# Causal rotary attention, layer norms and ternary feed-forward over eight batches

A Trainium2 kernel in raw Bass, and a series of changes to it. Each change is traced through the code, then its result is given.

Each engine runs `run`, which traces `iteration` for a priming pass (-1), batches 0 to 7 and a draining pass (8); one pass overlaps the feed-forward part of the previous batch, the attention of this batch and the projections of the next. Most matrix operands are kept as two float16 halves: the Scalar engine writes the high half, for activations from PSUM, and the Vector engine subtracts it to form the low half. Three `gen` banks rotate among projections and transposes and three `score` banks among score and maximum passes, while `pv` and `down` hold attention outputs and the second feed-forward product. `claim` and `claim_score` make the Tensor engine wait until the use three back has been drained, counted by `g_drained` and `s_drained`. All ordering between engines comes from semaphores whose counts accumulate over the batches.

## The inputs

The reference program's inputs, by name, type and shape:

~~~text
L0_attn_x: float32 [8, 512, 512]
L0_attn_w_attn: float32 [512, 1536]
L0_attn_b_attn: float32 [1536]
L0_attn_w_proj: float32 [512, 512]
L0_attn_b_proj: float32 [512]
L0_ffn_w_fc: float32 [2048, 512]
L0_ffn_w_proj: float32 [512, 2048]
~~~

## The kernel

This version passes the check below. Parts that the changes do not touch are left out, as marked.

~~~python
import numpy as np
from contextlib import ExitStack
import concourse.bass as bass
from concourse import mybir
BATCHES, T, E, HEADS = 8, 512, 512, 16
HD = E // HEADS
F = 4 * E
PARTS = 128
TB = T // PARTS
EC = E // PARTS
FC = F // PARTS
VW = 2 * HD + 1
THETA = 10000.0
W_UP = 16.0
S_UP = W_UP * W_UP
ROW_UP = 2.0 ** 15
P_LIFT = 12 * float(np.log(2.0))
BIAS_UP = 16.0
ATTN_SCALE = float(E) ** -0.5
PROJ_K = ATTN_SCALE / S_UP
P_UP = 1.0 / (PROJ_K * BIAS_UP)
EPS_LN, EPS_BIT = 1e-5, 1e-6
NEG = -1.0e30
QK_AT = {1: (0, 0), 2: (0, 1), 3: (1, 0), 4: (1, 1), 7: (2, 0), 8: (2, 1), 11: (3, 0), 12: (3, 1)}
DOWN_AT = {0: [(1, 0)], 5: [(1, 1), (1, 2)], 6: [(1, 3)], 9: [(2, 0), (2, 1)], 10: [(2, 2), (2, 3)],
           13: [(3, 0), (3, 1)], 14: [(3, 2), (3, 3)]}
FINAL_AT = {8: 1, 12: 2}
SQUARES_AT = 6
FINISH_AT = {6: 0, 9: 1, 13: 2}
FIRST_MAX = {8: 0, 11: 1, 12: 2}
PAIRS = FC // 2
PAIRS_BEFORE = PAIRS // 2
MAGNITUDE_AT = {4: 3, 7: 0, 8: 1, 11: 2}
PIECE_ORDER = tuple(MAGNITUDE_AT.values())
PAIR_AT = {0: 4, 2: 5, 5: 6, 7: 7}
PAIR2_AT = {h: PAIRS + h - 4 for h in range(4, 4 + PAIRS)}
STEP_MAX = {8: 0, 9: 1, 10: 2, 11: 3, 12: 4, 13: 5}
LATE_MAX = len(STEP_MAX)
EARLY = LATE_MAX + 1
MAX_AT = {0: 7, 2: 8, 3: 9, 5: 10, 7: 11, 8: 12, 9: 13, 11: 14, 12: 15}
SHIFT_AT = 15
X_AT = {8: 0, 10: 1, 12: 2, 15: 3}
X_NORM_AT = 6
CONSTS = 13
# ... lines 45 to 62 left out
N_FIRST = len(general_plan(False, False, True, False))
N_SETUP = len(general_plan(False, True, True, True))
N_USUAL = len(general_plan(True, True, True, False))
N_NO_NEXT = len(general_plan(True, True, False, False))
AFTER_O = N_USUAL - 1 - general_plan(True, True, True, False)["oT", 3]
# ... lines 68 to 75 left out
def score_base(j):
    return 0 if isinstance(j, int) and j < 0 else 3 * EARLY + 3 * (2 * HEADS - len(STEP_MAX)) * j
# ... lines 78 to 83 left out
def general_bank(j, k):
    at = general_base(j) if isinstance(j, int) else N_FIRST + N_SETUP
    return (at + k) % 3
assert N_USUAL % 3 == 0 and len(FIRST_MAX) + PAIRS_BEFORE == EARLY
def need(eng, semaphore, count):
    if not isinstance(count, int) or count > 0:
        eng.wait_ge(semaphore, count)
def build(nc, x, w_attn, b_attn, w_proj, b_proj, w_fc, w_down, rope, out):
    f32, f16, bf16 = mybir.dt.float32, mybir.dt.float16, mybir.dt.bfloat16
    ALU = mybir.AluOpType
    ACT = mybir.ActivationFunctionType
    AX = mybir.AxisListType
    HI, LO = 0, 1
    x_v = x.rearrange("(r p) e -> p r e", p=PARTS)
    out_v = out.rearrange("(r p) e -> r p e", p=PARTS)
    with ExitStack() as ctx:
        def sb(name, shape, dt):
            return ctx.enter_context(nc.sbuf_tensor(name, shape, dt))
        def sem(name):
            return ctx.enter_context(nc.semaphore(name))
# ... lines 104 to 117 left out
        mask_b = sb("mask_b", [PARTS, PARTS], bf16)
        mask_rows = sb("mask_rows", [PARTS, T], f32)
        mhalf = sb("mhalf", [PARTS, TB], f32)
        qk = sb("qk", [PARTS, 2, HEADS, T], f16)
        v_sb = sb("v_sb", [PARTS, TB, HEADS, VW], f16)
        qkn = sb("qkn", [PARTS, 2, 4, T], f16)
        hT = sb("hT", [PARTS, 2, FC, T], f16)
        xT = sb("xT", [PARTS, 2, EC, T], f16)
        x2T = sb("x2T", [PARTS, 2, EC, T], f16)
        xo = sb("xo", [PARTS, TB, E], f32)
        xn = sb("xn", [PARTS, 2, E], f32)
        x1 = sb("x1", [PARTS, TB, E], f32)
        probs = sb("probs", [PARTS, 2, 2, 1280], f16)
        acc = sb("acc", [PARTS, T], f32)
        acc_add = sb("acc_add", [PARTS, T], f32)
        oA = sb("oA", [PARTS, 2, TB, HD], f32)
        r_sum = sb("r_sum", [PARTS, 2, TB], f32)
        mx = sb("mx", [PARTS, PARTS], f32)
        m_f = sb("m_f", [HEADS * TB, PARTS], f32)
        m_half = sb("m_half", [HEADS * TB, 2, PARTS], f16)
        bn = sb("bn", [PARTS, 4, TB, 6], f32)
        mv = sb("mv", [PARTS, 4, TB, 2], f32)
        veps = sb("veps", [PARTS, 4, TB], f32)
        negm = sb("negm", [PARTS, 4, TB], f32)
        rstd = sb("rstd", [PARTS, 4, TB], f32)
        shift = sb("shift", [PARTS, 4, TB], f32)
        h_negm = sb("h_negm", [PARTS, TB], f32)
        h_msq = sb("h_msq", [PARTS, TB], f32)
        h_var = sb("h_var", [PARTS, TB], f32)
        e_fin = sb("e_fin", [PARTS, TB], f32)
        wait_copy = sb("wait_copy", [PARTS, 1], f32)
        gs = sb("gs", [PARTS, 2 * EC], f32)
# ... lines 150 to 155 left out
        PIECES = EC
# ... lines 157 to 173 left out
        score = [ctx.enter_context(nc.psum_tensor(f"score{i}", [PARTS, 512], f32)) for i in range(3)]
        gen = [ctx.enter_context(nc.psum_tensor(f"gen{i}", [PARTS, 512], f32)) for i in range(3)]
        pv = ctx.enter_context(nc.psum_tensor("pv", [PARTS, 512], f32))
        down = ctx.enter_context(nc.psum_tensor("down", [PARTS, 512], f32))
        SQ_STEPS = 3 * FC
        H_SUM, H_SQ = 264, 268
# ... lines 180 to 211 left out
        ln_pow = [sem(f"ln_pow{i}") for i in range(4)]
        ln_ready = [sem(f"ln_ready{i}") for i in range(4)]
        sq_step, out_ready = sem("sq_step"), sem("out_ready")
        signs = down[:, :].bitcast(f16)
        def block_at(s, tb):
            if s == tb:
                return PARTS * s
            return 512 + (PARTS * (tb - 1) if s == 0 else 384 if s == 2 else 512 + PARTS * (tb - 2))
        SCORE_W = (512, 512, 256)
        usual = (True, True, True, False)
        first = [(-1, False, False, True, False), (0, False, True, True, True), (1, *usual)]
        last = [(BATCHES - 1, True, True, False, False), (BATCHES, True, False, False, False)]
        def run(eng, iteration):
            for j, *what in first:
                iteration(j, *what)
            for j in range(2, BATCHES - 1):
                iteration(j, *usual)
            for j, *what in last:
                iteration(j, *what)
        block = ctx.enter_context(nc.Block())
        @block.sync
        def _(sp):
            sp.dma_start(xo[:, :, :], x_v[:, 0:TB, :]).then_inc(x_in, 16)
            wa_v = w_attn.rearrange("(c p) n -> p c n", p=PARTS)
            sp.dma_start(rope_sb.unsqueeze(1), rope.partition_broadcast(PARTS)).then_inc(rope_in, 16)
            sp.dma_start(wa_in[:, :, 2 * E:3 * E], wa_v[:, :, 2 * E:3 * E]).then_inc(wv_in, 16)
            for c in range(EC):
                sp.dma_start(wa_in[:, c, 0:2 * E], wa_v[:, c, 0:2 * E]).then_inc(wqk_in[c], 16)
            sp.wait_ge(rows_zero, 1)
            for p in (0, 32):
                sp.dma_start(vb_in[p:p + 1, :], b_attn[:, 2 * E:3 * E]).then_inc(rows_in, 16)
                sp.dma_start(pb_in[p:p + 1, :], b_proj[:, :]).then_inc(rows_in, 16)
            sp.dma_start(b_row, b_attn[:, 0:2 * E]).then_inc(rows_in, 16)
            sp.dma_start(x1[:, :, :], w_proj.rearrange("(c p) n -> p c n", p=PARTS)).then_inc(wp_in, 16)
            for i in PIECE_ORDER:
                if i < PIECES - 1:
                    sp.wait_ge(w_low, 2 + i + 2)
                per = FC // PIECES
                sp.dma_start(stage[:, len_piece * i:len_piece * (i + 1)].rearrange("p (u d) -> p u d", u=per),
                             w_fc.rearrange("(u p) d -> p u d", p=PARTS)[:, per * i:per * (i + 1), :]
                             ).then_inc(wfc_in[i], 16)
            sp.wait_ge(w_ready, 2)
            sp.dma_start(qk[96:98, 1, :, :], t16[96:98, 0, :].unsqueeze(1).to_broadcast([2, HEADS, T])
                         ).then_inc(k_rows, 16)
            def iteration(j, prev, here, nxt, setup):
                G, g0 = general_plan(prev, here, nxt, setup), general_base(j)
                S, s0 = score_plan(here, nxt), score_base(j)
                if nxt and here:
                    row = TB * (j + 1) if isinstance(j, int) else sp.snap(TB * (j + 1))
                    need(sp, xn_ready, TB * (j + 1))
                    if not setup:
                        sp.wait_ge(g_full, g0 - AFTER_O)
                    sp.dma_start(xo[:, :, :], x_v[:, bass.ds(row, TB), :]).then_inc(x_in, 16)
                def load_down(i):
                    sp.wait_ge(tern_ready, FC // PIECES * (i + 1))
                    sp.dma_start(stage[:, len_piece * i:len_piece * (i + 1)], w_down[PARTS * i:PARTS * (i + 1), :]
                                 ).then_inc(wdown_in[i], 16)
                if setup:
                    for i in range(PIECES - 1):
                        load_down(i)
                if here:
                    sp.wait_ge(g_drained, g0 + G["shift", 0] + 1)
                    for half in (HI, LO):
                        sp.dma_start(qk[96 + half:97 + half, 0, :, :].rearrange("o h (b t) -> o (h b) t", b=TB),
                                     m_half[:, half, :]).then_inc(shift_rows, 16)
                if setup:
                    load_down(PIECES - 1)
                def store(tb):
                    row = TB * (j - 1) + tb if isinstance(j, int) else sp.snap(TB * (j - 1) + tb)
                    sp.wait_ge(out_ready, TB * (j - 1) + tb + 1)
                    sp.dma_start(out_v[bass.ds(row, 1), :, :].rearrange("r p e -> p (r e)"), xn[:, tb % 2, :]
                                 ).then_inc(stored[tb % 2], 16)
                def stack(g):
                    if here:
                        n = max(4 * g + 3, max(h for h, what in QK_AT.items() if what[0] == g) + 2)
                        sp.wait_ge(s_full, s0 + S["scores", n] + 3)
                    else:
                        sp.wait_ge(g_drained, g0 + G["qk", (g, 1)] + 1)
                    for i in range(4):
                        src = qkn[HD * i:HD * (i + 1), g % 2, :, :]
                        head = qk[:, :, 4 * g + i, :]
                        sp.dma_start(head[0:32, :, :], src[:, 1:3, :]).then_inc(stacked[g], 16)
                        sp.dma_start(head[32:64, :, :], src[:, 0:3:2, :]).then_inc(stacked[g], 16)
                        sp.dma_start(head[64:96, :, :], src[:, 1:4:2, :]).then_inc(stacked[g], 16)
                for g in range(4):
                    if g == 3 and here:
                        if prev:
                            sp.wait_ge(down_full, TB * j)
                        if setup:
                            sp.wait_ge(tern_ready, 2 * FC)
                        row = TB * j if isinstance(j, int) else sp.snap(TB * j)
                        sp.dma_start(xres, x_v[:, bass.ds(row, TB), :]).then_inc(xres_in, 16)
                    if nxt:
                        stack(g)
                    if prev:
                        for tb in ((), (0, 1), (2,), (3,))[g]:
                            store(tb)
            run(sp, iteration)
            for half in stored:
                sp.wait_ge(half, 16 * 2 * BATCHES)
        @block.tensor
        def _(pe):
# ... lines 314 to 337 left out
            def iteration(j, prev, here, nxt, setup):
                G, g0 = general_plan(prev, here, nxt, setup), general_base(j)
                S, s0 = score_plan(here, nxt), score_base(j)
                def claim(name, n):
                    k = G[name, n]
                    need(pe, g_drained, g0 + k - 2)
                    return gen[general_bank(j, k)]
                def drained(name, n):
                    pe.wait_ge(g_drained, g0 + G[name, n] + 1)
                def claim_score(use, i):
                    need(pe, s_drained, s0 + S[use] + i - 2)
                    return score[i]
                def turn(bank, block):
                    for c in range(EC):
                        mm = nc.tensor.transpose(bank[:, PARTS * c:PARTS * (c + 1)], block(c), ident32[:, :])
                    return mm
                def products(bank, pairs, start=True, stop=True):
                    for n, (a, b) in enumerate(pairs):
                        mm = nc.tensor.matmul(bank[:, :], a, b, start=(start and n == 0),
                                              stop=(stop and n == len(pairs) - 1))
                    return mm
# ... lines 359 to 376 left out
                def square_sums():
                    pe.wait_ge(sq_step, SQ_STEPS * j if here else SQ_STEPS * (j - 1) + FC - 1)
                    for tb in range(TB):
                        mm = nc.tensor.matmul(pv[:, H_SQ + tb:H_SQ + tb + 1], acc[:, PARTS * tb:PARTS * (tb + 1)],
                                              ones32[:, 0:1], start=True, stop=True)
                    mm.then_inc(hsq_full, 1)
                def ffn_down(tb, part):
# ... lines 384 to 391 left out
                    if part == 3:
                        mm.then_inc(down_full, 1)
                def max_pass(u, ahead=0, in_general=False):
                    if u % 4 == 0:
                        pe.wait_ge(stacked[u // 4], 192 * (j + ahead + 1))
# ... lines 397 to 409 left out
                def scores(h):
                    def part(bank, at, s, t0, t1, start):
                        return nc.tensor.matmul(bank[:, at:at + t1 - t0], qk[0:98, 1, h, PARTS * s:PARTS * (s + 1)],
                                                qk[0:98, 0, h, t0:t1], start=start, stop=True, skip_group_check=True)
# ... lines 414 to 424 left out
                    part(bank, 0, 0, PARTS, T, True)
                    part(bank, 384, 2, 3 * PARTS, T, False).then_inc(s_full, 1)
                    bank = claim_score(("scores", h), 2)
                    part(bank, 0, 1, 2 * PARTS, T, True).then_inc(s_full, 1)
# ... lines 429 to 437 left out
                                mm = nc.tensor.matmul(pv[:, VW * tb:VW * (tb + 1)],
                                                      probs[:, h % 2, half, at:at + PARTS], v_sb[:, s, h, :],
                                                      start=(s == 0 and half == HI), stop=(s == tb and half == LO))
                    mm.then_inc(pv_full, 1)
                def x_turn(tb):
                    pe.wait_ge(xn_ready, TB * (j + 1) + tb + 1)
                    bank = claim("xT", tb)
                    turn(bank, lambda c: xn[:, tb % 2, PARTS * c:PARTS * (c + 1)]).then_inc(g_full, 1)
                def values(tb):
                    if not here and tb == 0:
                        drained("xT", 3)
                    bank = claim("v", tb)
                    rows = slice(PARTS * tb, PARTS * (tb + 1))
                    cols = slice(2 * E, 3 * E)
                    products(bank, [(xT[:, a, c, rows], wa[:, b, c, cols]) for c in range(EC)
                                    for a, b in ((HI, HI), (HI, LO), (LO, HI))] + [(lift[:, :], v_bias[:, :])]
                             ).then_inc(g_full, 1)
                def queries_keys(g, which):
                    if (g, which) == (0, 0) and here:
                        drained("xT", 3)
                    bank = claim("qk", (g, which))
                    cols = slice(E * which + PARTS * g, E * which + PARTS * (g + 1))
                    products(bank, [(wa[:, a, c, cols], xT[:, b, c, :]) for c in range(EC)
                                    for a, b in ((HI, HI), (HI, LO), (LO, HI))]).then_inc(g_full, 1)
                def o_turn(tb):
                    if tb == 0:
                        pe.wait_ge(o_ready, HEADS * (j + 1))
                    bank = claim("oT", tb)
                    turn(bank, lambda c: xo[:, tb, PARTS * c:PARTS * (c + 1)]).then_inc(g_full, 1)
                def project(tb):
                    if setup and tb == 0:
                        pe.wait_ge(w_ready, 3)
                    pe.wait_ge(oT_hi, TB * j + tb + 1)
                    bank = claim("proj", tb)
                    products(bank, [(lift[:, :], p_bias[:, :])] + [(oT[:, tb % 2, HI, c, :], wp[:, b, c, :])
                                                                  for c in range(EC) for b in (HI, LO)], stop=False)
                    drained("oT", tb)
                    products(bank, [(oT[:, tb % 2, LO, c, :], wp[:, HI, c, :]) for c in range(EC)], start=False
                             ).then_inc(g_full, 1)
                def x2_turn(tb):
                    pe.wait_ge(xn2_ready, TB * j + tb + 1)
                    bank = claim("x2T", tb)
                    turn(bank, lambda c: xn[:, tb % 2, PARTS * c:PARTS * (c + 1)]).then_inc(g_full, 1)
                for u in range(FC):
                    if here and u == SHIFT_AT:
                        pe.wait_ge(s_drained, s0 + S["max", HEADS - 1] + 3)
                        bank = claim("shift", 0)
                        nc.tensor.transpose(bank[:, 0:PARTS], mx[:, :], ident32[:, :]).then_inc(g_full, 1)
                    if here and u == 0:
                        max_pass(MAX_AT[0])
                    if prev:
# ... lines 489 to 497 left out
                    if nxt and u in X_AT:
                        x_turn(X_AT[u])
                if prev:
                    ffn_down(0, 0)
                    ffn_down(0, 1)
                    hidden_sums(FC - 2)
                    hidden_sums(FC - 1)
                if here:
                    scores(0)
                if prev:
                    ffn_down(0, 2)
                    ffn_down(0, 3)
                    if not here:
                        square_sums()
                if nxt and not here:
                    pe.wait_ge(w_low, 2)
                    for tb in range(TB):
                        values(tb)
                    pe.wait_ge(w_low, 2 + EC)
                for h in range(HEADS):
                    if nxt and h in QK_AT:
                        queries_keys(*QK_AT[h])
                        if not here and QK_AT[h] == (0, 0):
                            bias_columns()
                        if not here and h in FIRST_MAX:
                            max_pass(FIRST_MAX[h], 1)
                        if not here and QK_AT[h] == (3, 1):
                            gamma_total(0)
                    pieces = DOWN_AT.get(h, ()) if prev else ()
                    if h:
                        for tb, part in pieces:
                            ffn_down(tb, part)
                    if here:
                        if h + 1 < HEADS:
# ... lines 532 to 576 left out
        def _(act):
            def high(out, in_, bias=None, scale=1.0):
                if bias is None:
                    return nc.scalar.activation(out, in_, ACT.Copy, scale=scale)
                return nc.scalar.activation(out, in_, ACT.Identity, bias=bias, scale=scale)
            def iteration(j, prev, here, nxt, setup):
                G, g0 = general_plan(prev, here, nxt, setup), general_base(j)
                S, s0 = score_plan(here, nxt), score_base(j)
                def filled(name, n):
                    k = G[name, n]
                    act.wait_ge(g_full, g0 + k + 1)
                    return gen[general_bank(j, k)]
                def blocks(bank, n=PARTS):
                    return bank[:, :].rearrange("p (c t) -> p c t", t=n)
# ... lines 591 to 601 left out
                def normalise(tb):
                    nc.scalar.activation(xn[:, tb % 2, :], xo[:, tb, :], ACT.Identity, bias=shift[:, LX, tb:tb + 1],
                                         scale=rstd[:, LX, tb:tb + 1]).then_inc(xn_ready, 1)
                def x_turned(tb):
                    high(xT[:, HI, :, PARTS * tb:PARTS * (tb + 1)], blocks(filled("xT", tb))).then_inc(xT_hi, 1)
                def values(tb):
                    bank = filled("v", tb)
                    if here and tb == 0:
                        act.wait_ge(pv_full, HEADS * (j + 1))
                    high(v_sb[:, tb, :, 0:HD], blocks(bank, HD)).then_inc(v_hi, 1)
                def queries_keys(g, which):
                    bank = filled("qk", (g, which))
                    if not here and (g, which) == (0, 0):
                        act.wait_ge(w_ready, 2)
                    if which == 0:
                        need(act, stacked[(g - 2) % 4], 192 * (j + 1 + (1 if g >= 2 else 0)))
                    high(qkn[:, g % 2, 1 + which, :], bank[:, :], bias=qk_bias[:, EC * which + g:EC * which + g + 1]
                         ).then_inc(qk_hi, 1)
# ... lines 620 to 626 left out
                def final(tb):
                    act.wait_ge(ln_ready[LF], TB * (j - 1) + tb + 1)
                    nc.scalar.activation(xn[:, tb % 2, :], xn[:, tb % 2, :], ACT.Identity, bias=shift[:, LF, tb:tb + 1],
                                         scale=rstd[:, LF, tb:tb + 1]).then_inc(fin_ready, 1)
                def o_turned(tb):
                    high(oT[:, tb % 2, HI, :, :], blocks(filled("oT", tb))).then_inc(oT_hi, 1)
                def copy_y(tb):
                    bank = filled("proj", tb)
                    need(act, x1_ready, TB * j + tb - 1)
                    nc.scalar.activation(y_sb[:, tb % 2, :], bank[:, :], ACT.Copy).then_inc(y_copied, 1)
# ... lines 637 to 648 left out
                def x2_turned(tb):
                    high(x2T[:, HI, :, PARTS * tb:PARTS * (tb + 1)], blocks(filled("x2T", tb))).then_inc(x2T_hi, 1)
# ... lines 651 to 753 left out
        def _(dve):
            V = nc.vector
            def low(out, whole, hi):
                return V.tensor_tensor(out, whole, hi, ALU.subtract)
# ... lines 758 to 761 left out
            def rotation(c):
                cos2 = rope_sb[:, 0:E].unsqueeze(1).to_broadcast([PARTS, 2, E])
                dve.wait_ge(wqk_in[c], 16)
                if c >= 2:
                    dve.wait_ge(w_low, 2 + c - 1)
                V.tensor_tensor(rot1[:, c % 2, :].rearrange("p (a e) -> p a e", a=2),
                                wa_in[:, c, 0:2 * E].rearrange("p (a e) -> p a e", a=2), cos2, ALU.mult
                                ).then_inc(rot_step, 1)
            def rotated_low(c):
                dve.wait_ge(wqk_hi, c + 1)
                V.scalar_tensor_tensor(out=wa[:, LO, c, 0:2 * E], in0=rot1[:, c % 2, :], scalar=W_UP,
                                       in1=wa[:, HI, c, 0:2 * E], op0=ALU.mult, op1=ALU.subtract).then_inc(w_low, 1)
            def value_weights():
                dve.wait_ge(wv_hi, 1)
                for c in range(EC):
                    last_op = V.scalar_tensor_tensor(out=wa[:, LO, c, 2 * E:3 * E], in0=wa_in[:, c, 2 * E:3 * E],
                                                     scalar=W_UP, in1=wa[:, HI, c, 2 * E:3 * E],
                                                     op0=ALU.mult, op1=ALU.subtract)
                last_op.then_inc(w_low, 1)
                dve.wait_ge(rows_in, 80)
                V.tensor_copy(v_bias[:, :], vb_in).then_inc(bias_step, 1)
                V.tensor_scalar(p_bias[:, :], pb_in, P_UP, None, ALU.mult).then_inc(bias_step, 1)
                dve.wait_ge(bias_step, 2)
                low(v_bias[32:33, :], vb_in[32:33, :], v_bias[32:33, :]).then_inc(w_low, 1)
                c_row = rope_sb[0:1, 0:E].unsqueeze(1).to_broadcast([1, 2, E])
                V.tensor_tensor(b_r1.rearrange("p (a e) -> p a e", a=2), b_row.rearrange("p (a e) -> p a e", a=2),
                                c_row, ALU.mult).then_inc(bias_step, 1)
                V.scalar_tensor_tensor(out=p_bias[32:33, :], in0=pb_in[32:33, :], scalar=P_UP,
                                       in1=p_bias[32:33, :], op0=ALU.mult, op1=ALU.subtract).then_inc(w_ready, 1)
            def biases():
                dve.wait_ge(bias_step, 3)
                dve.wait_ge(rot_cross, 2 * EC + 2)
                V.tensor_tensor(b_r1, b_r1, b_r2, ALU.add).then_inc(bias_step, 1)
            def bias_ready():
                dve.wait_ge(bias_cols, 1)
                V.tensor_scalar(qk_bias[:, :], down[:, 0:2 * EC], W_UP, None, ALU.mult).then_inc(w_ready, 1)
            def projection_weights():
                dve.wait_ge(wp_hi, 1)
                for c in range(EC):
                    last_op = V.scalar_tensor_tensor(out=wp[:, LO, c, :], in0=x1[:, c, :], scalar=W_UP,
                                                     in1=wp[:, HI, c, :], op0=ALU.mult, op1=ALU.subtract)
                last_op.then_inc(w_ready, 1)
            def iteration(j, prev, here, nxt, setup):
                G, g0 = general_plan(prev, here, nxt, setup), general_base(j)
                S, s0 = score_plan(here, nxt), score_base(j)
                def bank_of(name, n):
                    return gen[general_bank(j, G[name, n])]
                def blocks(bank, n=PARTS):
                    return bank[:, :].rearrange("p (c t) -> p c t", t=n)
                def magnitude(m):
                    dve.wait_ge(g_sums, PIECES * (m + 1))
                    V.tensor_reduce(gt[:, m:m + 1], gs[:, PIECES * m:PIECES * (m + 1)], AX.X, ALU.add
                                    ).then_inc(g_step, 1)
                def thresholds(m):
# ... lines 816 to 822 left out
                    V.tensor_scalar(theta[:, m, 1:2], gam[:, m:m + 1], EPS_BIT, -0.5, ALU.add, ALU.mult
                                    ).then_inc(g_step, 1)
                    V.tensor_tensor(g_sq[:, m:m + 1], gam[:, m:m + 1], gam[:, m:m + 1], ALU.mult).then_inc(g_step, 1)
                    dve.wait_ge(g_step, s0 + 4)
                    if m == 1:
                        V.reciprocal(g_sq[:, 0:1], g_sq[:, 1:2]).then_inc(g_step, 1)
                        dve.wait_ge(g_step, s0 + 5)
                        V.tensor_scalar(c_fin[:, :], g_sq[:, 0:1], EPS_LN, None, ALU.mult).then_inc(g_step, 1)
                        dve.wait_ge(g_step, s0 + 6)
                def ternary(pair):
# ... lines 833 to 847 left out
                def hidden_low(u):
                    dve.wait_ge(h_full, FC * (j - 1) + u + 1)
                    low(hT[:, LO, u, :], bank_of("up", u)[:, :], hT[:, HI, u, :]).then_inc(g_drained, 1)
                def maxima(u, ahead=0, in_general=False):
                    if in_general:
                        dve.wait_ge(g_full, g0 + G["next max", 3 * u + 2] + 1)
                    else:
                        dve.wait_ge(s_full, s0 + S["next max" if ahead else "max", u] + 3)
                    V.tensor_copy(wait_copy[:, :], mhalf[:, 0:1])
                    for i, tbs in enumerate(((3,), (0, 2), (1,))):
                        bank = bank_of("next max", 3 * u + i) if in_general else score[i]
                        at = 0
                        for tb in tbs:
                            n = PARTS * (tb + 1)
                            part = bank[:, at:at + n]
                            op = V.tensor_tensor_reduce(part, part, mask_rows[:, T - n:T], 1.0, -3.0e38, ALU.add,
                                                        ALU.max, mx[:, TB * u + tb:TB * u + tb + 1])
                            at += n
                        op.then_inc(g_drained if in_general else s_drained, 1)
                def halve_maxima():
                    bank = bank_of("shift", 0)
                    dve.wait_ge(g_full, g0 + G["shift", 0] + 1)
                    V.tensor_scalar(m_f[:, :], bank[0:HEADS * TB, 0:PARTS], -1.0 / ROW_UP, P_LIFT * S_UP / ROW_UP,
                                    ALU.mult, ALU.add).then_inc(m_neg, 1)
                    dve.wait_ge(m_neg, j + 1)
                    V.tensor_copy(m_half[:, HI, :], m_f[:, :]).then_inc(m_hi, 1)
                    dve.wait_ge(m_hi, j + 1)
                    low(m_half[:, LO, :], m_f[:, :], m_half[:, HI, :]).then_inc(g_drained, 1)
                def moments(ln, tb):
                    V.tensor_scalar(negm[:, ln, tb:tb + 1], bn[:, ln, tb, 1:2], bn[:, ln, tb, 4:5], -0.5,
                                    ALU.add, ALU.mult)
                    V.bn_aggr(mv[:, ln, tb, :], bn[:, ln, tb, :]).then_inc(mv_done[ln], 1)
                def terms(ln, tbs, *var_ops):
                    V.tensor_scalar(veps[:, ln, tbs], mv[:, ln, tbs, 1], *var_ops).then_inc(ln_terms[ln], 1)
                def x_moments(tb):
                    if tb == 0:
                        dve.wait_ge(x_in, 16 * (j + 2))
                    V.bn_stats(bn[:, LX, tb, :], xo[:, tb, :]).then_inc(bn_done[LX], 1)
                    dve.wait_ge(bn_done[LX], TB * (j + 1) + tb + 1)
                    moments(LX, tb)
# ... lines 888 to 897 left out
                def hidden_variance():
                    if here:
                        dve.wait_ge(pv_full, HEADS * j + SQUARES_AT + 1)
                    dve.wait_ge(hsq_full, j)
                    V.tensor_tensor(h_msq[:, :], h_negm[:, :], h_negm[:, :], ALU.mult).then_inc(h_step, 1)
                    dve.wait_ge(h_step, 3 * (j - 1) + 2)
                    V.scalar_tensor_tensor(out=h_var[:, :], in0=pv[:, H_SQ:H_SQ + TB], scalar=1.0 / F,
                                           in1=h_msq[:, :], op0=ALU.mult, op1=ALU.subtract).then_inc(h_step, 1)
                    dve.wait_ge(h_step, 3 * (j - 1) + 3)
                    V.tensor_scalar(e_fin[:, :], h_var[:, :], EPS_BIT, c_fin[:, 0:1], ALU.add, ALU.mult
                                    ).then_inc(h_terms, 1)
                def final(tb):
                    n = TB * (j - 1) + tb
                    dve.wait_ge(down_full, n + 1)
                    need(dve, stored[tb % 2], 16 * (2 * (j - 1) + tb // 2))
                    V.scalar_tensor_tensor(out=xn[:, tb % 2, :], in0=c_sum[:, :], scalar=h_negm[:, tb:tb + 1],
                                           in1=down[:, :], op0=ALU.mult, op1=ALU.add).then_inc(down_drained, 1)
                def final_moments(tb):
                    n = TB * (j - 1) + tb
                    dve.wait_ge(down_drained, n + 1)
                    V.bn_stats(bn[:, LF, tb, :], xn[:, tb % 2, :]).then_inc(bn_done[LF], 1)
                    dve.wait_ge(bn_done[LF], n + 1)
                    moments(LF, tb)
                def final_terms(tb):
                    n = TB * (j - 1) + tb
                    if tb == 0:
                        dve.wait_ge(h_terms, j)
                    dve.wait_ge(mv_done[LF], n + 1)
                    V.tensor_tensor(veps[:, LF, tb:tb + 1], mv[:, LF, tb, 1:2], e_fin[:, tb:tb + 1], ALU.add
                                    ).then_inc(ln_terms[LF], 1)
                def x_low(tb):
                    dve.wait_ge(xT_hi, TB * (j + 1) + tb + 1)
                    cols = slice(PARTS * tb, PARTS * (tb + 1))
                    low(xT[:, LO, :, cols], blocks(bank_of("xT", tb)), xT[:, HI, :, cols]).then_inc(g_drained, 1)
                def v_low(tb):
                    dve.wait_ge(v_hi, TB * (j + 1) + tb + 1)
                    low(v_sb[:, tb, :, HD + 1:VW], blocks(bank_of("v", tb), HD), v_sb[:, tb, :, 0:HD]
                        ).then_inc(g_drained, 1)
                def qk_low(g, which):
                    dve.wait_ge(qk_hi, 8 * (j + 1) + 2 * g + which + 1)
                    V.scalar_tensor_tensor(out=qkn[:, g % 2, 3 * which, :], in0=bank_of("qk", (g, which))[:, :],
                                           scalar=qk_bias[:, EC * which + g:EC * which + g + 1],
                                           in1=qkn[:, g % 2, 1 + which, :], op0=ALU.add, op1=ALU.subtract
                                           ).then_inc(g_drained, 1)
                def probs_low(h):
                    for i, n in enumerate(SCORE_W):
                        dve.wait_ge(exp_full, 48 * j + 3 * h + i + 1)
                        at = 512 * i
                        low(probs[:, h % 2, LO, at:at + n], score[i][:, 0:n], probs[:, h % 2, HI, at:at + n]
                            ).then_inc(s_drained, 1)
                def head_output(h):
                    n = HEADS * j + h
                    dve.wait_ge(pv_full, n + 1)
                    res = pv[:, 0:VW * TB].rearrange("p (b w) -> p b w", b=TB)
                    V.reciprocal(r_sum[:, h % 2, :], res[:, :, HD]).then_inc(o_recip, 1)
                    pairs = bass.AP(pv, 0, [[512, PARTS], [VW, TB], [1, HD], [HD + 1, 2]])
                    V.tensor_reduce(oA[:, h % 2, :, :], pairs, AX.X, ALU.add).then_inc(pv_drained, 1)
                    if h == 0 and nxt:
                        dve.wait_ge(xn_ready, TB * (j + 2))
                    dve.wait_ge(o_recip, n + 1)
                    dve.wait_ge(pv_drained, n + 1)
                    V.tensor_tensor(xo[:, :, HD * h:HD * (h + 1)], oA[:, h % 2, :, :],
                                    r_sum[:, h % 2, :].unsqueeze(2).to_broadcast([PARTS, TB, HD]), ALU.mult
                                    ).then_inc(o_ready, 1)
                def o_low(tb):
                    dve.wait_ge(oT_hi, TB * j + tb + 1)
                    low(oT[:, tb % 2, LO, :, :], blocks(bank_of("oT", tb)), oT[:, tb % 2, HI, :, :]
                        ).then_inc(g_drained, 1)
                def y_moments(tb):
                    n = TB * j + tb
                    dve.wait_ge(y_copied, n + 1)
                    V.bn_stats(bn[:, LP, tb, :], bank_of("proj", tb)[:, :]).then_inc(g_drained, 1)
                    dve.wait_ge(g_drained, g0 + G["proj", tb] + 1)
                    moments(LP, tb)
                    dve.wait_ge(mv_done[LP], n + 1)
                    terms(LP, slice(tb, tb + 1), EPS_LN / PROJ_K ** 2, None, ALU.add)
                def first_sum(tb):
                    n = TB * j + tb
                    dve.wait_ge(xb_ready, n + 1)
                    V.scalar_tensor_tensor(out=x1[:, tb, :], in0=y_sb[:, tb % 2, :], scalar=rstd[:, LP, tb:tb + 1],
                                           in1=xres[:, tb, :], op0=ALU.mult, op1=ALU.add).then_inc(x1_ready, 1)
                    dve.wait_ge(x1_ready, n + 1)
                    V.bn_stats(bn[:, L1, tb, :], x1[:, tb, :]).then_inc(bn_done[L1], 1)
# ... lines 981 to 984 left out
                def x2_low(tb):
                    dve.wait_ge(x2T_hi, TB * j + tb + 1)
                    cols = slice(PARTS * tb, PARTS * (tb + 1))
                    low(x2T[:, LO, :, cols], blocks(bank_of("x2T", tb)), x2T[:, HI, :, cols]).then_inc(g_drained, 1)
                for u in range(FC):
                    if setup and u in PAIR_AT:
# ... lines 991 to 1031 left out
                for h in range(HEADS):
# ... lines 1033 to 1035 left out
                        if not here and QK_AT[h] == (3, 1):
                            magnitude(0)
                        qk_low(*QK_AT[h])
                    if nxt and not here and h in FIRST_MAX:
                        maxima(FIRST_MAX[h], 1)
                    if nxt and not here and h == 3:
                        projection_weights()
                    if prev and h in FINAL_AT:
                        final(FINAL_AT[h])
                    if prev and here and h == SQUARES_AT:
                        hidden_variance()
                        final_terms(0)
                    if here:
                        if nxt and h in STEP_MAX:
                            maxima(STEP_MAX[h], 1, in_general=True)
                        if h + 1 < HEADS:
                            probs_low(h + 1)
                        head_output(h)
                    if prev and h in FINAL_AT:
                        final_moments(FINAL_AT[h])
                        final_terms(FINAL_AT[h])
                    if setup and h == 2:
                        thresholds(1)
                    if setup and h + 1 in PAIR2_AT:
                        ternary(PAIR2_AT[h + 1])
                if nxt and not here:
                    thresholds(0)
                    dve.wait_ge(k_rows, 16)
                    for pair in range(PAIRS_BEFORE):
                        ternary(pair)
                        maxima(len(FIRST_MAX) + pair, 1)
                if prev and not here:
                    final(3)
# ... lines 1069 to 1106 left out
        def _(pool):
            P = nc.gpsimd
            n_const = [0]
            def const(op):
                op.then_inc(consts, 1)
                n_const[0] += 1
# ... lines 1113 to 1131 left out
            def crossed(out, w, n):
# ... lines 1133 to 1135 left out
                for k in range(2):
                    sin = s2[:, :, k].unsqueeze(1).to_broadcast([n, 2, E // 2])
                    P.tensor_tensor(o2[:, :, :, k], w2[:, :, :, 1 - k], sin, ALU.mult).then_inc(rot_cross, 1)
            def crossed_weights():
                pool.wait_ge(rope_in, 16)
# ... lines 1141 to 1147 left out
            def iteration(j, prev, here, nxt, setup):
# ... lines 1149 to 1158 left out
                def power1(ln, b, tb):
                    n = TB * b + tb + 1
                    power(ln, slice(tb, tb + 1), n, n)
                def squares(u):
                    if not here:
                        if u:
                            pool.wait_ge(h_full, FC * (j - 1) + u + 1)
                            if u >= 2:
                                pool.wait_ge(sq_step, SQ_STEPS * (j - 1) + u - 1)
                            P.tensor_tensor(acc[:, :], acc[:, :], xn[:, u % 2, :], ALU.add).then_inc(sq_step, 1)
                        return
                    pool.wait_ge(g_drained, g0 + G["up", u] + 1)
# ... lines 1171 to 1173 left out
                    whole = acc_add if u else acc
                    P.tensor_tensor(whole[:, :], hT[:, HI, u, :], hT[:, LO, u, :], ALU.add).then_inc(sq_step, 1)
                    pool.wait_ge(sq_step, n + 1)
                    P.tensor_tensor(whole[:, :], whole[:, :], whole[:, :], ALU.mult).then_inc(sq_step, 1 if u else 2)
                    if u:
                        pool.wait_ge(sq_step, n + 2)
                        P.tensor_tensor(acc[:, :], acc[:, :], acc_add[:, :], ALU.add).then_inc(sq_step, 1)
                def under(n):
                    m, u = divmod(n, FC)
# ... lines 1183 to 1188 left out
                def finish(tb):
                    n = TB * (j - 1) + tb
                    pool.wait_ge(fin_ready, n + 1)
                    P.tensor_tensor(xn[:, tb % 2, :], xn[:, tb % 2, :], x1[:, tb, :], ALU.add).then_inc(out_ready, 1)
                for u in range(FC):
                    if prev:
# ... lines 1195 to 1226 left out
def kernel(L0_attn_x, L0_attn_w_attn, L0_attn_b_attn, L0_attn_w_proj, L0_attn_b_proj, L0_ffn_w_fc, L0_ffn_w_proj):
# ... lines 1228 to 1240 left out
    args = [nc.dram_tensor(n, a.shape, mybir.dt.float32, kind="ExternalInput").ap() for n, a in arrays.items()]
    out = nc.dram_tensor("out", (BATCHES * T, E), mybir.dt.float32, kind="ExternalOutput").ap()
# ... lines 1243 to 1246 left out
~~~

## The check

Each version is built for the chip and then run in the instruction-level simulator with its race detector on. The run must end, and the outputs must be finite and agree with the reference within bounds. A version can fail by a data race (a PSUM bank conflict among them), a semaphore race, a deadlock, NaN or inf, wrong values, a read of memory that it has not written, or a refusal by the build. The simulator fills memory that was never written with NaN and refuses most reads of bytes that still belong to an earlier tile.

## Change 1, to the kernel above

~~~diff
--- before.py
+++ after.py
@@ -450,7 +450,7 @@
                     rows = slice(PARTS * tb, PARTS * (tb + 1))
                     cols = slice(2 * E, 3 * E)
                     products(bank, [(xT[:, a, c, rows], wa[:, b, c, cols]) for c in range(EC)
-                                    for a, b in ((HI, HI), (HI, LO), (LO, HI))] + [(lift[:, :], v_bias[:, :])]
+                                    for a, b in ((HI, HI), (HI, LO), (LO, HI))]
                              ).then_inc(g_full, 1)
                 def queries_keys(g, which):
                     if (g, which) == (0, 0) and here:
@@ -467,10 +467,11 @@
                 def project(tb):
                     if setup and tb == 0:
                         pe.wait_ge(w_ready, 3)
+                    bank = claim("proj", tb)
+                    products(bank, [(lift[:, :], p_bias[:, :])], stop=False)
                     pe.wait_ge(oT_hi, TB * j + tb + 1)
-                    bank = claim("proj", tb)
-                    products(bank, [(lift[:, :], p_bias[:, :])] + [(oT[:, tb % 2, HI, c, :], wp[:, b, c, :])
-                                                                  for c in range(EC) for b in (HI, LO)], stop=False)
+                    products(bank, [(oT[:, tb % 2, HI, c, :], wp[:, b, c, :]) for c in range(EC) for b in (HI, LO)],
+                             start=False, stop=False)
                     drained("oT", tb)
                     products(bank, [(oT[:, tb % 2, LO, c, :], wp[:, HI, c, :]) for c in range(EC)], start=False
                              ).then_inc(g_full, 1)
@@ -510,10 +511,10 @@
                     if not here:
                         square_sums()
                 if nxt and not here:
-                    pe.wait_ge(w_low, 2)
+                    pe.wait_ge(w_low, 1)
                     for tb in range(TB):
                         values(tb)
-                    pe.wait_ge(w_low, 2 + EC)
+                    pe.wait_ge(w_low, 1 + EC)
                 for h in range(HEADS):
                     if nxt and h in QK_AT:
                         queries_keys(*QK_AT[h])
~~~

The change drops the `v_bias` product from `values`, issues the `p_bias` product in `project` before the `oT_hi` wait, and lowers both `w_low` waits in the tensor engine's stream by one. Two things are to be checked: whether `w_low` at `1 + EC` implies that every `rotated_low` write to `wa` has finished, and whether the output still accounts for the value bias without `v_bias` in `values`.

`w_low` receives six increments: two in `value_weights` (the last value-column write, then the `v_bias` low row) and one from each `rotated_low(c)`, c = 0 to 3. `rotation(c)` counts them in that order, since its `2 + c - 1` is reached with `rotated_low(c - 2)`. So `1 + EC` = 5 is reached with `rotated_low(2)`. `rotated_low(c)` waits for `wqk_hi` at c + 1, the signal for `wa[:, HI, c, 0:2 * E]`, so 5 vouches for the high halves of chunks 0 to 2 only.

`queries_keys(0, 0)` follows and multiplies by `wa[:, a, c, cols]` for all four chunks. Its first product on chunk 3 reads `wa[:, HI, 3, cols]`, and the count does not place the Scalar engine's write of that half before it. That is a data race on `wa`.

`values` now sums only `xT` times `wa`, `v_sb` is filled without a bias, and `p_bias` comes from `pb_in` alone. The value bias is therefore lost, a second fault. The race is met first, in pass -1, before any output exists.

Verdict: it fails with a data race.

Result: the version failed with a data race.

~~~text
RaceCondition: Single-core race (core 0)
READ(wa) without proper synchronization with prior op WRITE(wa) which is Activation instruction #16, but this READ is only synchronized with Activation instructions through #14.
Prior Instruction I-11773 : ACT Activation wait:S[rot_done]>=4 out=[dt.float16@wa_set+4608:[[12288, 128], [1, 1024]]] in=[dt.float32@qk_set+1024:[[8192, 128], [1, 1024]], 0, 16, 0] func=ActivationFunctionType.Copy  update:S[wqk_hi]++1
Current Instruction I-715 :  PE Matmult out=[dt.float32@gen2_set:[[512, 128], [1, 512]]] in=[dt.float16@xT_set+1536:[[4096, 128], [1, 512]], dt.float16@wa_set+4608:[[12288, 128], [1, 128]]] start_tensor_calc=False stop_tensor_calc=False tile_size=(128, 128) tile_position=(0, 0) 
~~~

## Change 2, to the kernel above

~~~diff
--- before.py
+++ after.py
@@ -450,7 +450,7 @@
                     rows = slice(PARTS * tb, PARTS * (tb + 1))
                     cols = slice(2 * E, 3 * E)
                     products(bank, [(xT[:, a, c, rows], wa[:, b, c, cols]) for c in range(EC)
-                                    for a, b in ((HI, HI), (HI, LO), (LO, HI))] + [(lift[:, :], v_bias[:, :])]
+                                    for a, b in ((HI, HI), (HI, LO), (LO, HI))]
                              ).then_inc(g_full, 1)
                 def queries_keys(g, which):
                     if (g, which) == (0, 0) and here:
@@ -467,10 +467,11 @@
                 def project(tb):
                     if setup and tb == 0:
                         pe.wait_ge(w_ready, 3)
+                    bank = claim("proj", tb)
+                    products(bank, [(lift[:, :], p_bias[:, :])], stop=False)
                     pe.wait_ge(oT_hi, TB * j + tb + 1)
-                    bank = claim("proj", tb)
-                    products(bank, [(lift[:, :], p_bias[:, :])] + [(oT[:, tb % 2, HI, c, :], wp[:, b, c, :])
-                                                                  for c in range(EC) for b in (HI, LO)], stop=False)
+                    products(bank, [(oT[:, tb % 2, HI, c, :], wp[:, b, c, :]) for c in range(EC) for b in (HI, LO)],
+                             start=False, stop=False)
                     drained("oT", tb)
                     products(bank, [(oT[:, tb % 2, LO, c, :], wp[:, HI, c, :]) for c in range(EC)], start=False
                              ).then_inc(g_full, 1)
~~~

The change drops the `v_bias` product from `values`, and in `project` claims the bank and issues the `p_bias` product before the `oT_hi` wait, leaving the `w_low` waits alone. Two things are to be checked: whether the output still accounts for the value bias without that product, and whether `claim("proj", tb)` ahead of `oT_hi` can always be satisfied, with the split `products` calls forming one accumulation.

The product `(lift[:, :], v_bias[:, :])` was the one place where the bias entered a value bank. What remains is `xT` times `wa`; the Scalar engine copies it by `high(v_sb[:, tb, :, 0:HD], ...)` with no bias argument, and `v_low` subtracts that copy from the same bank. `p_bias` is formed from `pb_in`, which is loaded from `b_proj`, so it carries no share of `b_attn`. Attention rows are divided by their sum, so the missing bias would have reached `wp` as one fixed vector per token. The moments in `y_moments` are taken over features, and normalising removes neither that vector nor its effect.

In `project`, `claim` and the `oT_hi` wait both preceded the products and nothing between them signals another engine, so swapping them closes no circle. `w_ready` at 3 still comes first. Only the `p_bias` product has start set, over the whole bank; the other two calls pass `start=False`, so one sum forms.

Every token is therefore computed as if the value bias were zero, and the output departs from the reference.

Verdict: it gives wrong values.

Result: the version gave wrong values.

~~~text
output 0 (8, 512, 512): relative error 2.859e-02 (under 2e-2 is asked for); farthest at (5, 164, 469): -0.5147373676300049 for -0.3049342632293701
~~~

## Change 3, to the kernel above

~~~diff
--- before.py
+++ after.py
@@ -130,8 +130,8 @@
         probs = sb("probs", [PARTS, 2, 2, 1280], f16)
         acc = sb("acc", [PARTS, T], f32)
         acc_add = sb("acc_add", [PARTS, T], f32)
-        oA = sb("oA", [PARTS, 2, TB, HD], f32)
-        r_sum = sb("r_sum", [PARTS, 2, TB], f32)
+        oA = sb("oA", [PARTS, TB, HD], f32)
+        r_sum = sb("r_sum", [PARTS, TB], f32)
         mx = sb("mx", [PARTS, PARTS], f32)
         m_f = sb("m_f", [HEADS * TB, PARTS], f32)
         m_half = sb("m_half", [HEADS * TB, 2, PARTS], f16)
@@ -224,7 +224,7 @@
         def run(eng, iteration):
             for j, *what in first:
                 iteration(j, *what)
-            for j in range(2, BATCHES - 1):
+            with eng.Fori(2, BATCHES - 1) as j:
                 iteration(j, *usual)
             for j, *what in last:
                 iteration(j, *what)
@@ -949,15 +949,15 @@
                     n = HEADS * j + h
                     dve.wait_ge(pv_full, n + 1)
                     res = pv[:, 0:VW * TB].rearrange("p (b w) -> p b w", b=TB)
-                    V.reciprocal(r_sum[:, h % 2, :], res[:, :, HD]).then_inc(o_recip, 1)
+                    V.reciprocal(r_sum[:, :], res[:, :, HD]).then_inc(o_recip, 1)
                     pairs = bass.AP(pv, 0, [[512, PARTS], [VW, TB], [1, HD], [HD + 1, 2]])
-                    V.tensor_reduce(oA[:, h % 2, :, :], pairs, AX.X, ALU.add).then_inc(pv_drained, 1)
+                    V.tensor_reduce(oA[:, :, :], pairs, AX.X, ALU.add).then_inc(pv_drained, 1)
                     if h == 0 and nxt:
                         dve.wait_ge(xn_ready, TB * (j + 2))
                     dve.wait_ge(o_recip, n + 1)
                     dve.wait_ge(pv_drained, n + 1)
-                    V.tensor_tensor(xo[:, :, HD * h:HD * (h + 1)], oA[:, h % 2, :, :],
-                                    r_sum[:, h % 2, :].unsqueeze(2).to_broadcast([PARTS, TB, HD]), ALU.mult
+                    V.tensor_tensor(xo[:, :, HD * h:HD * (h + 1)], oA[:, :, :],
+                                    r_sum[:, :].unsqueeze(2).to_broadcast([PARTS, TB, HD]), ALU.mult
                                     ).then_inc(o_ready, 1)
                 def o_low(tb):
                     dve.wait_ge(oT_hi, TB * j + tb + 1)
@@ -1048,9 +1048,9 @@
                     if here:
                         if nxt and h in STEP_MAX:
                             maxima(STEP_MAX[h], 1, in_general=True)
+                        head_output(h)
                         if h + 1 < HEADS:
                             probs_low(h + 1)
-                        head_output(h)
                     if prev and h in FINAL_AT:
                         final_moments(FINAL_AT[h])
                         final_terms(FINAL_AT[h])
~~~

The change single-buffers `oA` and `r_sum`, makes the middle batches an `eng.Fori` loop, and calls `head_output(h)` before `probs_low(h + 1)`. Two things are to be checked: whether `pv_full` for head `h` can be reached without `probs_low(h + 1)` having drained the `score` banks, and whether each head's reads of `oA` and `r_sum` finish before the next head's writes.

The products that raise `pv_full` for head h read `probs[:, h % 2, half, at:at + PARTS]`, whose low half comes from `probs_low(h)`. `claim_score` asks for the drain three uses back; with three banks per head, `scores(h + 1)` asks for the drains of `probs_low(h)`. For heads 1 to 15 the new order issues `probs_low(h)` right after `head_output(h - 1)`, still ahead of `head_output(h)`. Nothing behind `pv_full` for head h needs `probs_low(h + 1)`, and head 0's `xn_ready` wait adds nothing, since `x_turn(3)` makes the Tensor engine wait for the same count before `scores(0)`, so no circle forms.

Head h's multiply reads `oA` and `r_sum`; the three subtractions of `probs_low(h + 1)` follow it and raise `s_drained`. Head h + 1's products read that low half, so `pv_full` at n + 2 follows those subtractions. The Trainium skill's TensorE page calls the Vector queue strict FIFO, so the multiply is done before them. From head 15 to the next batch, `o_turn(0)` waits for `o_ready` at `HEADS * (j + 1)` ahead of that batch's products.

In the register loop, `N_USUAL % 3 == 0` fixes the banks and every buffer parity comes from `h`, `tb`, `g` or `u`.

Verdict: it passes the check.

Result: the version passed the check.

## Change 4, to the kernel above

~~~diff
--- before.py
+++ after.py
@@ -224,7 +224,7 @@
         def run(eng, iteration):
             for j, *what in first:
                 iteration(j, *what)
-            for j in range(2, BATCHES - 1):
+            with eng.Fori(2, BATCHES - 1) as j:
                 iteration(j, *usual)
             for j, *what in last:
                 iteration(j, *what)
~~~

The change replaces the Python loop over batches 2 to `BATCHES - 2` in `run` with an `eng.Fori` loop, so `j` becomes a register there. Two things are to be checked: whether `general_bank` names the same `gen` bank for every pass of the one traced body, and whether the semaphore counts and DMA rows computed from `j` equal those of the unrolled iterations.

`general_bank` gives use `k` of an integer batch the bank `(general_base(j) + k) % 3` and of a register batch `(N_FIRST + N_SETUP + k) % 3`. Pass -1 makes `N_FIRST` uses and batch 0 `N_SETUP`, so batch 1 starts at exactly that sum. Each usual batch then adds `N_USUAL`, which the assert makes a multiple of 3. The base keeps the same remainder for batches 2 to 6, so one traced body names the right bank on every trip, for `claim`, `filled` and `bank_of` alike.

Semaphore counts are affine in `j`: `score_base` is 21 + 78 `j`, and waits such as `TB * (j + 1)` or `HEADS * j + h + 1` take the register unchanged. `need` drops only integer counts of zero or less; at `j` = 2 the `stored` count is already 32, so a register wait skips nothing and adds nothing. Rows go through `sp.snap`, so `TB * (j + 1)`, `TB * j` and `TB * (j - 1) + tb` are the rows of the five unrolled batches. Alternating buffers are chosen by `h`, `tb`, `g` or `u`, never by `j`, so the choice of buffer does not differ between trips.

Verdict: it passes the check.

Result: the version passed the check.
